# A change to a kernel

A Trainium2 kernel in Tile. Each change is traced through the code before it is run; then its result is given, and at the end why.

## The reference

~~~python
import numpy as np
import jax
import jax.numpy as jnp
def _softmax(x, axis=-1):
    return jax.nn.softmax(x, axis=axis)
def _gelu(x):
    return jax.nn.gelu(x, approximate=True)
def _silu(x):
    return jax.nn.silu(x)
def _sigmoid(x):
    return jax.nn.sigmoid(x)
def _layernorm(x, axis=-1, eps=1e-05):
    m = jnp.mean(x, axis=axis, keepdims=True)
    v = jnp.var(x, axis=axis, keepdims=True)
    return (x - m) / jnp.sqrt(v + eps)
def _scatter_add(tgt, idx, src, axis=0):
    return tgt.at[idx].add(src)
def _segment_sum(src, seg, n):
    return jax.ops.segment_sum(src, seg, n)
kernel_name = 'mk_macaron_d1_jaxref_r8_b32a26'
def setup_inputs(seed: int=0):
    np.random.seed(seed)
    _w = jnp.asarray
    def _L0_attn_setup():
        import jax, jax.numpy as jnp
        import numpy as np
        D_MODEL = 256
        N_HEADS = 16
        HEAD_DIM = D_MODEL // N_HEADS
        ROPE_THETA = 10000.0
        BATCH = 2
        SEQ_LEN = 256
        def _apply_rope(x):
            S = x.shape[2]
            inv_freq = 1.0 / ROPE_THETA ** (jnp.arange(0, HEAD_DIM, 2, dtype=jnp.float32) / HEAD_DIM)
            t = jnp.arange(S, dtype=jnp.float32)
            freqs = jnp.outer(t, inv_freq)
            cos = jnp.cos(freqs)
            sin = jnp.sin(freqs)
            x1 = x[..., 0::2]
            x2 = x[..., 1::2]
            rot = jnp.stack([x1 * cos - x2 * sin, x1 * sin + x2 * cos], axis=-1)
            return rot.reshape(x.shape)
        key = jax.random.key(seed)
        ks = jax.random.split(key, 5)
        scale = 1.0 / np.sqrt(D_MODEL)
        x = jax.random.normal(ks[0], (BATCH, SEQ_LEN, D_MODEL), dtype=jnp.float32)
        Wq = jax.random.normal(ks[1], (D_MODEL, D_MODEL), dtype=jnp.float32) * scale
        Wk = jax.random.normal(ks[2], (D_MODEL, D_MODEL), dtype=jnp.float32) * scale
        Wv = jax.random.normal(ks[3], (D_MODEL, D_MODEL), dtype=jnp.float32) * scale
        Wo = jax.random.normal(ks[4], (D_MODEL, D_MODEL), dtype=jnp.float32) * scale
        return {'x': x, 'Wq': Wq, 'Wk': Wk, 'Wv': Wv, 'Wo': Wo}
    _L0_attn_in = _L0_attn_setup()
    def _L0_ffn_setup():
        import jax, jax.numpy as jnp
        import numpy as np
        EPS = 1e-08
        def _bit_quant(w):
            scale = jnp.maximum(jnp.mean(jnp.abs(w)), EPS)
            w_ternary = jnp.clip(jnp.round(w / scale), -1.0, 1.0)
            return w + jax.lax.stop_gradient(w_ternary - w)
        key = jax.random.key(seed)
        k = jax.random.split(key, 5)
        emb, dff = (256, 1024)
        B, S = (4, 256)
        x = jax.random.normal(k[0], (B, S, emb), dtype=jnp.float32)
        w1 = jax.random.normal(k[1], (dff, emb), dtype=jnp.float32) * 0.02
        b1 = jax.random.normal(k[2], (dff,), dtype=jnp.float32) * 0.02
        w2 = jax.random.normal(k[3], (emb, dff), dtype=jnp.float32) * 0.02
        b2 = jax.random.normal(k[4], (emb,), dtype=jnp.float32) * 0.02
        return {'x': x, 'w1': w1, 'b1': b1, 'w2': w2, 'b2': b2}
    _L0_ffn_in = _L0_ffn_setup()
    _d = {'L0_attn_x': _L0_attn_in['x'], 'L0_attn_Wq': _L0_attn_in['Wq'], 'L0_attn_Wk': _L0_attn_in['Wk'], 'L0_attn_Wv': _L0_attn_in['Wv'], 'L0_attn_Wo': _L0_attn_in['Wo'], 'L0_ffn_w1': _L0_ffn_in['w1'], 'L0_ffn_b1': _L0_ffn_in['b1'], 'L0_ffn_w2': _L0_ffn_in['w2'], 'L0_ffn_b2': _L0_ffn_in['b2']}
    _x0 = _d['L0_attn_x']
    _d['L0_attn_x'] = jax.random.normal(jax.random.fold_in(jax.random.key(seed), 1), (16, 256, 256), dtype=_x0.dtype)
    del _x0
    return _d
def reference(L0_attn_x, L0_attn_Wq, L0_attn_Wk, L0_attn_Wv, L0_attn_Wo, L0_ffn_w1, L0_ffn_b1, L0_ffn_w2, L0_ffn_b2):
    def _L0_attn_ref(x, Wq, Wk, Wv, Wo):
        import jax, jax.numpy as jnp
        import numpy as np
        D_MODEL = 256
        N_HEADS = 16
        HEAD_DIM = D_MODEL // N_HEADS
        ROPE_THETA = 10000.0
        BATCH = 2
        SEQ_LEN = 256
        def _apply_rope(x):
            S = x.shape[2]
            inv_freq = 1.0 / ROPE_THETA ** (jnp.arange(0, HEAD_DIM, 2, dtype=jnp.float32) / HEAD_DIM)
            t = jnp.arange(S, dtype=jnp.float32)
            freqs = jnp.outer(t, inv_freq)
            cos = jnp.cos(freqs)
            sin = jnp.sin(freqs)
            x1 = x[..., 0::2]
            x2 = x[..., 1::2]
            rot = jnp.stack([x1 * cos - x2 * sin, x1 * sin + x2 * cos], axis=-1)
            return rot.reshape(x.shape)
        B, S, _ = x.shape
        q = (x @ Wq.T).reshape(B, S, N_HEADS, HEAD_DIM).transpose(0, 2, 1, 3)
        k = (x @ Wk.T).reshape(B, S, N_HEADS, HEAD_DIM).transpose(0, 2, 1, 3)
        v = (x @ Wv.T).reshape(B, S, N_HEADS, HEAD_DIM).transpose(0, 2, 1, 3)
        q = _apply_rope(q)
        k = _apply_rope(k)
        scores = jnp.einsum('bhqd,bhkd->bhqk', q, k) / np.sqrt(HEAD_DIM).astype(np.float32)
        causal = jnp.tril(jnp.ones((S, S), dtype=bool))
        scores = jnp.where(causal, scores, -jnp.inf)
        attn = jax.nn.softmax(scores, axis=-1)
        out = jnp.einsum('bhqk,bhkd->bhqd', attn, v)
        out = out.transpose(0, 2, 1, 3).reshape(B, S, N_HEADS * HEAD_DIM)
        return out @ Wo.T
    def _L0_ffn_ref(x, w1, b1, w2, b2):
        import jax, jax.numpy as jnp
        import numpy as np
        EPS = 1e-08
        def _bit_quant(w):
            scale = jnp.maximum(jnp.mean(jnp.abs(w)), EPS)
            w_ternary = jnp.clip(jnp.round(w / scale), -1.0, 1.0)
            return w + jax.lax.stop_gradient(w_ternary - w)
        w1q = _bit_quant(w1)
        w2q = _bit_quant(w2)
        h = jnp.einsum('bsd,fd->bsf', x, w1q) + b1
        h = jax.nn.gelu(h, approximate=False)
        return jnp.einsum('bsf,df->bsd', h, w2q) + b2
    x = L0_attn_x
    x = x + 0.5 * _L0_ffn_ref(_layernorm(x, axis=-1), L0_ffn_w1, L0_ffn_b1, L0_ffn_w2, L0_ffn_b2)
    x = x + _L0_attn_ref(_layernorm(x, axis=-1), L0_attn_Wq, L0_attn_Wk, L0_attn_Wv, L0_attn_Wo)
    x = x + 0.5 * _L0_ffn_ref(_layernorm(x, axis=-1), L0_ffn_w1, L0_ffn_b1, L0_ffn_w2, L0_ffn_b2)
    return x
_drawn_inputs = setup_inputs
def setup_inputs(seed=0):
    import zlib
    import numpy as np
    out = dict(_drawn_inputs(seed))
    spreads = {}
    factors = {'L0_attn_Wq': 8.0,
     'L0_attn_Wk': 8.0,
     'L0_attn_Wv': 8.0,
     'L0_attn_Wo': 8.0,
     'L0_ffn_b1': 8.0,
     'L0_ffn_b2': 200.0}
    for name, (base, spread) in spreads.items():
        noise = np.random.default_rng([zlib.crc32(name.encode()), seed]).standard_normal(out[name].shape)
        drawn = base * np.exp(spread * noise) if base else spread * noise
        out[name] = jnp.asarray(drawn.astype(out[name].dtype))
    for name, factor in factors.items():
        out[name] = (out[name] * factor).astype(out[name].dtype)
    return out
~~~

## The kernel

This version passes the check below.

~~~python
from contextlib import ExitStack
import concourse.bass as bass
import concourse.tile as tile
from concourse import mybir
from concourse.masks import make_causal_mask, make_identity
from concourse._compat import with_exitstack
FP = mybir.dt.float32
FR = mybir.dt.float32r
AF = mybir.ActivationFunctionType
ALU = mybir.AluOpType
AX = mybir.AxisListType
PSUM = bass.MemoryType.PSUM
P = 128
D = 256
KC = D // P
FF = 1024
NFC = FF // P
H = 16
HD = D // H
S = 256
LN_EPS = 1e-5
QUANT_EPS = 1e-8
MASKED = -1e30
@with_exitstack
def kernel_body(
    ctx: ExitStack,
    tc: tile.TileContext,
    x: bass.AP,
    wqkvT: bass.AP,
    woT: bass.AP,
    w1T: bass.AP,
    b1T: bass.AP,
    w2T: bass.AP,
    b2: bass.AP,
    rope_c: bass.AP,
    rope_s: bass.AP,
    out: bass.AP,
):
    nc = tc.nc
    NT = x.shape[0]
    NB = NT // S
    NTILE = NT // P
    BT = 4
    TB = BT * P
    NBLK = NT // TB
    const = ctx.enter_context(tc.tile_pool(name="const", bufs=1))
    state = ctx.enter_context(tc.tile_pool(name="state", bufs=1))
    small = ctx.enter_context(tc.tile_pool(name="small", bufs=4))
    fp = ctx.enter_context(tc.tile_pool(name="ffn", bufs=2))
    pp = ctx.enter_context(tc.tile_pool(name="proj", bufs=2))
    hp = ctx.enter_context(tc.tile_pool(name="heads", bufs=2))
    prp = ctx.enter_context(tc.tile_pool(name="probs", bufs=4))
    ps_w = ctx.enter_context(tc.tile_pool(name="ps_w", bufs=1, space=PSUM))
    ps_m = ctx.enter_context(tc.tile_pool(name="ps_m", bufs=3, space=PSUM))
    ps_mm = ctx.enter_context(tc.tile_pool(name="ps_mm", bufs=3, space=PSUM))
    w1q = const.tile([P, KC, FF], FR, name="w1q")
    w2q = const.tile([P, NFC, D], FR, name="w2q")
    wqkv = const.tile([P, KC, 3 * D], FP, name="wqkv")
    wo = const.tile([P, KC, D], FP, name="wo")
    b1_sb = const.tile([P, NFC], FP, name="b1_sb")
    b2_sb = const.tile([P, D], FP, name="b2_sb")
    cos_sb = const.tile([P, 2, HD], FP, name="cos_sb")
    sin_sb = const.tile([P, 2, HD], FP, name="sin_sb")
    xs = [state.tile([P, BT, D], FP, name=f"x_{i}") for i in range(NBLK)]
    strips = [state.tile([P, 2, 2 * H, 32], FP, name=f"strips_{i}") for i in range(2)]
    flat1, flat2 = (t.rearrange("p c h d -> p (c h d)") for t in strips)
    w1 = flat1.rearrange("p (k f) -> p k f", k=KC)
    w2 = flat2.rearrange("p (k d) -> p k d", k=NFC)
    def load_x(i, t0=0, t1=BT, queue=nc.sync):
        rows = slice(i * TB + t0 * P, i * TB + t1 * P)
        queue.dma_start(
            out=xs[i][:, t0:t1, :], in_=x[rows, :].rearrange("(n p) d -> p n d", p=P)
        )
    for t, queue in ((0, nc.sync), (2, nc.scalar)):
        load_x(0, t, t + 2, queue)
    for k, queue in enumerate((nc.sync, nc.scalar)):
        queue.dma_start(out=w1[:, k, :], in_=w1T[k * P : (k + 1) * P, :])
    nc.sync.dma_start(out=b1_sb, in_=b1T)
    nc.sync.dma_start(out=w2, in_=w2T.rearrange("(k p) d -> p k d", p=P))
    nc.sync.dma_start(out=b2_sb, in_=b2.to_broadcast([P, D]))
    for i in range(1, NBLK):
        load_x(i)
    nc.sync.dma_start(out=wqkv, in_=wqkvT.rearrange("(k p) f -> p k f", p=P))
    nc.sync.dma_start(out=wo, in_=woT.rearrange("(k p) f -> p k f", p=P))
    nc.sync.dma_start(out=cos_sb, in_=rope_c.rearrange("(c p) d -> p c d", p=P))
    nc.sync.dma_start(out=sin_sb, in_=rope_s.rearrange("(c p) d -> p c d", p=P))
    ident = const.tile([P, P], FP, name="ident")
    make_identity(nc, ident)
    averaging = const.tile([P, P], FP, name="averaging")
    nc.gpsimd.memset(averaging, 1.0 / (D * FF))
    mask_q = const.tile([P, S], FP, name="mask_q")
    nc.gpsimd.memset(mask_q[:, 0:P], 0.0)
    make_causal_mask(nc, mask_q[:, P:S], mask_val=MASKED)
    mask_k = const.tile([P, P], FP, name="mask_k")
    nc.gpsimd.memset(mask_k, 0.0)
    nc.gpsimd.affine_select(
        out=mask_k,
        in_=mask_k,
        compare_op=ALU.is_ge,
        fill=MASKED,
        base=0,
        pattern=[[1, P]],
        channel_multiplier=-1,
    )
    power = const.tile([P, BT], FP, name="power")
    nc.gpsimd.memset(power, -0.5)
    warm = const.tile([P, 1], FP, name="warm")
    nc.scalar.activation(warm, power[:, 0:1], AF.Gelu)
    vals = [state.tile([P, 2, H, 32], FP, name=f"vals_{i}") for i in range(4)]
    for v in vals:
        nc.gpsimd.memset(v, 0.0)
        nc.gpsimd.memset(v[:, :, :, HD : HD + 1], 1.0)
    mv = [state.tile([P, NTILE, 2], FP, name=f"mv_{i}") for i in range(3)]
    rstd = [state.tile([P, NTILE], FP, name=f"rstd_{i}") for i in range(3)]
    class InOrder:
        def __init__(self, engine):
            self.engine = engine
        def __getattr__(self, name):
            def traced(*args, **kwargs):
                return tc.keep_in_program_order(getattr(self.engine, name)(*args, **kwargs))
            return traced
    tensor, vector, scalar, gpsimd = (
        InOrder(engine) for engine in (nc.tensor, nc.vector, nc.scalar, nc.gpsimd)
    )
    def tokens(n):
        return xs[n // BT][:, n % BT, :]
    def stats(ln, n):
        st = small.tile([P, 6], FP, name="st")
        vector.bn_stats(st, tokens(n))
        vector.bn_aggr(mv[ln][:, n, :], st)
    def finish_stats(ln, first, n):
        var = small.tile([P, BT], FP, name="var")
        gpsimd.tensor_scalar(
            var[:, 0:n], mv[ln][:, first : first + n, 1], LN_EPS, 1.0, ALU.add, ALU.mult
        )
        gpsimd.tensor_tensor(
            rstd[ln][:, first : first + n], var[:, 0:n], power[:, 0:n], ALU.pow
        )
    def normalize(ln, n, to):
        vector.tensor_scalar(
            to,
            tokens(n),
            mv[ln][:, n, 0:1],
            rstd[ln][:, n : n + 1],
            ALU.subtract,
            ALU.mult,
        )
    half = [small.tile([P, 2], FP, name=f"half_{n}", bufs=1) for n in range(2)]
    def threshold(n):
        flat = (flat1, flat2)[n]
        mean = ps_mm.tile([P, 1], FP, name="mm")
        for k in range(2):
            total = small.tile([P, 1], FP, name="total")
            part = flat[:, k * FF : (k + 1) * FF]
            if n == 0:
                vector.tensor_reduce(total, part, AX.X, ALU.add, apply_absolute_value=True)
            else:
                size = w2q[:, k * NFC // 2 : (k + 1) * NFC // 2, :]
                scalar.activation(
                    size.rearrange("p k d -> p (k d)"), part, AF.Abs, accum_out=total
                )
            tensor.matmul(mean, averaging, total, start=(k == 0), stop=(k == 1))
        for k, factor in enumerate((0.5, -0.5)):
            vector.tensor_scalar(
                half[n][:, k : k + 1], mean, QUANT_EPS, factor, ALU.max, ALU.mult
            )
    def signs(n, of):
        w, to = of((w1, w2)[n]), of((w1q, w2q)[n])
        vector.tensor_scalar(to, w, half[n][:, 1:2], None, ALU.is_lt)
        vector.scalar_tensor_tensor(
            to, w, half[n][:, 0:1], to.bitcast(FP), ALU.is_gt, ALU.subtract
        )
    def clear_strips(n):
        gpsimd.memset(strips[n], 0.0)
        gpsimd.memset(strips[n][:, :, H:, HD : HD + 1], 1.0)
    LATE = 2
    def ffn(ln, after):
        xn, xnT, hT, ys = {}, {}, {}, {}
        def measure(i):
            if ln == 0:
                for t in range(BT):
                    stats(0, i * BT + t)
                finish_stats(0, i * BT, BT)
        def prepare(i):
            xn[i] = fp.tile([P, BT, D], FP, name="xn", bufs=1)
            for t in range(BT):
                normalize(ln, i * BT + t, xn[i][:, t, :])
            xnT[i] = [fp.tile([P, KC, TB], FR, name=f"xnT_{n}") for n in range(2)]
        def add_bias(i):
            gpsimd.tensor_add(xs[i], xs[i], b2_sb.unsqueeze(1).to_broadcast([P, BT, D]))
        def turn_in(i, k):
            tp = ps_mm.tile([P, TB], FP, name="mm")
            for t in range(BT):
                tensor.transpose(
                    tp[:, t * P : (t + 1) * P], xn[i][:, t, k * P : (k + 1) * P], ident
                )
            high, rest = (xnT[i][n][:, k, :] for n in range(2))
            scalar.copy(high, tp)
            vector.tensor_sub(rest, tp, high.bitcast(FP))
        def up(i, f):
            h = ps_m.tile([P, TB], FP, name="m")
            for n in range(2):
                for k in range(KC):
                    tensor.matmul(
                        h,
                        w1q[:, k, f * P : (f + 1) * P],
                        xnT[i][n][:, k, :],
                        start=(n == 0 and k == 0),
                        stop=(n == 1 and k == KC - 1),
                    )
            high = fp.tile([P, TB], FR, name="h_high", bufs=LATE + 3)
            rest = fp.tile([P, TB], FR, name="h_rest", bufs=LATE + 3)
            whole = fp.tile([P, TB], FP, name="h_whole", bufs=3)
            scalar.activation(high, h, AF.Gelu, bias=b1_sb[:, f : f + 1])
            scalar.activation(whole, h, AF.Gelu, bias=b1_sb[:, f : f + 1])
            engine = gpsimd if f in (1, 3, 5) else vector
            engine.tensor_sub(rest, whole, high.bitcast(FP))
            hT[i, f] = (high, rest)
        def down(i, f):
            if f == 0:
                ys[i] = ps_w.tile([P, BT, D], FP, name="w")
            parts = hT.pop((i, f))
            for t in range(BT):
                for n in range(2):
                    tensor.matmul(
                        ys[i][:, t, :],
                        parts[n][:, t * P : (t + 1) * P],
                        w2q[:, f, :],
                        start=(f == 0 and n == 0 and t % 2 == 0),
                        stop=(f == NFC - 1 and n == 1 and t % 2 == 1),
                    )
            if f == NFC - 1:
                for t in range(0, BT, 2):
                    xt = xs[i][:, t : t + 2, :]
                    vector.scalar_tensor_tensor(
                        xt, ys[i][:, t : t + 2, :], 0.5, xt, ALU.mult, ALU.add
                    )
                    after(i, t)
        def begin():
            measure(0)
            if ln == 0:
                threshold(0)
            prepare(0)
            if ln == 0:
                signs(0, lambda w: w[:, :, 0 : FF // 2])
            for k in range(KC):
                turn_in(0, k)
            if ln == 0:
                signs(0, lambda w: w[:, :, FF // 2 :])
                clear_strips(0)
                threshold(1)
        def step(u):
            i, f = divmod(u, NFC)
            if i < NBLK:
                up(i, f)
                if ln == 0 and u in (0, 3):
                    part = slice(0, NFC // 2) if u == 0 else slice(NFC // 2, NFC)
                    signs(1, lambda w: w[:, part, :])
                if ln == 0 and u == 4:
                    clear_strips(1)
                    gpsimd.tensor_scalar(b2_sb, b2_sb, 0.5, 0.0, ALU.mult, ALU.add)
                if i + 1 < NBLK:
                    if f == 1:
                        measure(i + 1)
                    if f == 3:
                        prepare(i + 1)
                    if f in (5, 6):
                        turn_in(i + 1, f - 5)
                if f == 6:
                    add_bias(i)
            if u >= LATE:
                j, g = divmod(u - LATE, NFC)
                for n in () if g == 0 else (0, 1) if g == 1 else (g,):
                    down(j, n)
        return begin, step
    FFN_STEPS = NBLK * NFC + LATE
    def after_first(i, t):
        for n in range(2):
            stats(1, i * BT + t + n)
        if t == BT - 2:
            finish_stats(1, i * BT, BT)
    xnT, qT, kT, mT, o, oT = {}, {}, {}, {}, {}, {}
    pT, sums = {}, {}
    def turn_x(b):
        xn = pp.tile([P, 2, D], FP, name="xn_a", bufs=1)
        for c in range(2):
            normalize(1, 2 * b + c, xn[:, c, :])
        tp = ps_mm.tile([P, KC, S], FP, name="mm")
        for k in range(KC):
            for c in range(2):
                tensor.transpose(
                    tp[:, k, c * P : (c + 1) * P], xn[:, c, k * P : (k + 1) * P], ident
                )
        xnT[b] = pp.tile([P, KC, S], FP, name="xnT_a")
        scalar.copy(xnT[b], tp)
    def project(b, c, cols):
        to = ps_mm.tile([P, cols.stop - cols.start], FP, name="mm")
        for k in range(KC):
            tensor.matmul(
                to,
                xnT[b][:, k, c * P : (c + 1) * P],
                wqkv[:, k, cols],
                start=(k == 0),
                stop=(k == KC - 1),
            )
        return to
    def project_qk(b, c):
        qk = pp.tile([P, 2 * H, HD], FP, name="qk")
        scalar.copy(qk.rearrange("p h d -> p (h d)"), project(b, c, slice(0, 2 * D)))
        t1 = pp.tile([P, 2 * H, HD], FP, name="t1", bufs=1)
        t2 = pp.tile([P, 2 * H, HD], FP, name="t2", bufs=1)
        cos = cos_sb[:, c, :].unsqueeze(1)
        sin = sin_sb[:, c, :].unsqueeze(1)
        gpsimd.tensor_mul(t1, qk, cos.to_broadcast([P, 2 * H, HD]))
        for i in range(2):
            gpsimd.tensor_mul(
                t2[:, :, i::2],
                qk[:, :, 1 - i :: 2],
                sin[:, :, i::2].to_broadcast([P, 2 * H, HD // 2]),
            )
        gpsimd.tensor_add(strips[b % 2][:, c, :, 0:HD], t1, t2)
    def project_v(b, c):
        v = project(b, c, slice(2 * D, 3 * D))
        scalar.copy(vals[b % 4][:, c, :, 0:HD], v.rearrange("p (h d) -> p h d", d=HD))
    def turn(b, to, first, groups):
        tp = ps_mm.tile([P, 2, S], FP, name="mm")
        for n, g in enumerate(groups):
            for c in range(2):
                h = first + 4 * g
                tensor.transpose(
                    tp[:, n, c * P : (c + 1) * P],
                    strips[b % 2][:, c, h : h + 4, :].rearrange("p h d -> p (h d)"),
                    ident,
                )
        scalar.copy(to[:, groups[0] : groups[-1] + 1, :], tp)
    def turn_qk(b, half):
        if half == 0:
            qT[b] = hp.tile([P, 4, S], FP, name="qT")
            kT[b] = hp.tile([P, 4, S], FP, name="kT", bufs=3)
        groups = (2 * half, 2 * half + 1)
        turn(b, qT[b], 0, groups)
        turn(b, kT[b], H, groups)
    def turn_max(b, half):
        if half == 0:
            mT[b] = hp.tile([P, 4, S], FP, name="mT")
        turn(b, mT[b], 0, (2 * half, 2 * half + 1))
    def scores(bw, pw, bm, pm):
        w = ps_w.tile([P, 2, 512], FP, name="w") if bw is not None else None
        m = [ps_m.tile([P, 512], FP, name="m") for j in range(2)] if bm is not None else None
        for c in range(2):
            for j in range(2):
                if w is not None:
                    h = 2 * pw + j
                    rows, g = slice(32 * (h % 4), 32 * (h % 4) + HD + 1), h // 4
                    tensor.matmul(
                        w[:, j, c * S : S + c * P],
                        kT[bw][rows, g, c * P : (c + 1) * P],
                        mT[bw][rows, g, c * P : S],
                        start=(c == 0),
                        stop=(c == 1),
                    )
                if m is not None:
                    h = 2 * pm + j
                    rows, g = slice(32 * (h % 4), 32 * (h % 4) + HD), h // 4
                    tensor.matmul(
                        m[j][:, c * P : c * P + (c + 1) * P],
                        qT[bm][rows, g, c * P : (c + 1) * P],
                        kT[bm][rows, g, 0 : (c + 1) * P],
                        start=(c == 0),
                        stop=(c == 1),
                    )
        if w is not None:
            at = w.rearrange("p h (d w) -> p h d w", w=2 * P)[:, :, :, 0:P]
            mask = mask_k.unsqueeze(1).unsqueeze(1).to_broadcast([P, 2, 2, P])
            vector.tensor_add(at, at, mask)
        if m is not None:
            for j in range(2):
                for c in range(2):
                    cols = (c + 1) * P
                    vector.tensor_tensor_reduce(
                        out=pp.tile([P, S], FP, name="masked")[:, 0:cols],
                        in0=m[j][:, c * P : c * P + cols],
                        in1=mask_q[:, S - cols : S],
                        scale=-1.0,
                        scalar=-MASKED,
                        op0=ALU.add,
                        op1=ALU.min,
                        accum_out=strips[bm % 2][:, c, 2 * pm + j, HD : HD + 1],
                    )
        if w is not None:
            t = prp.tile([P, 2, S + P], FP, name="pT")
            scalar.activation(t, w[:, :, 0 : S + P], AF.Exp, scale=HD**-0.5)
            pT[bw, pw] = t
    def attend(b, g):
        av = ps_mm.tile([P, S], FP, name="mm")
        for c in range(2):
            for r in range(4):
                tensor.matmul(
                    av[32 * r : 32 * r + 32, c * P : S],
                    vals[b % 4][:, c, 4 * g + r, :],
                    pT[b, 2 * g + r // 2][:, r % 2, c * S : S + c * P],
                    start=(c == 0),
                    stop=(c == 1),
                )
        if g % 2 == 0:
            sums[b, g // 2] = pp.tile([P, 2, S], FP, name="avs")
        scalar.copy(sums[b, g // 2][:, g % 2, :], av)
    def divide(b, half):
        if half == 0:
            o[b] = pp.tile([P, 2, H, HD], FP, name="o")
        tp = ps_mm.tile([P, 2, 8, 32], FP, name="mm")
        for c in range(2):
            for n in range(2):
                tensor.transpose(
                    tp[:, c, 4 * n : 4 * n + 4, :].rearrange("p h d -> p (h d)"),
                    sums[b, half][:, n, c * P : (c + 1) * P],
                    ident,
                )
        inv = pp.tile([P, 2, 8, 1], FP, name="inv")
        vector.reciprocal(inv, tp[:, :, :, HD : HD + 1])
        vector.tensor_mul(
            o[b][:, :, 8 * half : 8 * half + 8, :],
            tp[:, :, :, 0:HD],
            inv.to_broadcast([P, 2, 8, HD]),
        )
    def turn_out(b):
        tp = ps_mm.tile([P, KC, S], FP, name="mm")
        for k in range(KC):
            for c in range(2):
                tensor.transpose(
                    tp[:, k, c * P : (c + 1) * P],
                    o[b][:, c, 8 * k : 8 * k + 8, :].rearrange("p h d -> p (h d)"),
                    ident,
                )
        oT[b] = pp.tile([P, KC, S], FP, name="oT")
        scalar.copy(oT[b], tp)
    def project_out(b):
        y = ps_mm.tile([P, 2, D], FP, name="mm")
        for c in range(2):
            for k in range(KC):
                tensor.matmul(
                    y[:, c, :],
                    oT[b][:, k, c * P : (c + 1) * P],
                    wo[:, k, :],
                    start=(k == 0),
                    stop=(k == KC - 1),
                )
        at = 2 * b % BT
        xt = xs[2 * b // BT][:, at : at + 2, :]
        vector.tensor_add(xt, y, xt)
        for c in range(2):
            stats(2, 2 * b + c)
        finish_stats(2, 2 * b, 2)
    def slot(b, p):
        bw, bm = (n if 0 <= n < NB else None for n in (b - 1, b))
        if bw is not None or bm is not None:
            scores(bw, p, bm, p ^ 1)
        next_, up, now, past, last = (
            n if 0 <= n < NB else None for n in (b + 2, b + 1, b, b - 1, b - 2)
        )
        if p == 0:
            if last is not None:
                attend(last, 3)
            if past is not None:
                turn_max(past, 1)
            if now is not None:
                turn_qk(now, 1)
        if p == 1:
            if last is not None:
                divide(last, 1)
            if up is not None:
                project_qk(up, 0)
        if p == 2:
            if past is not None:
                attend(past, 0)
            if up is not None:
                project_v(up, 0)
        if p == 3:
            if last is not None:
                turn_out(last)
            if up is not None:
                project_qk(up, 1)
        if p == 4:
            if past is not None:
                attend(past, 1)
            if up is not None:
                project_v(up, 1)
        if p == 5 and last is not None:
            project_out(last)
        if p == 6:
            if past is not None:
                attend(past, 2)
            if now is not None:
                turn_max(now, 0)
            if next_ is not None:
                turn_x(next_)
        if p == 7:
            if past is not None:
                divide(past, 0)
            if up is not None:
                turn_qk(up, 0)
    head = [
        lambda: turn_x(0),
        lambda: project_qk(0, 0),
        lambda: project_v(0, 0),
        lambda: project_qk(0, 1),
        lambda: project_v(0, 1),
        lambda: turn_x(1),
        lambda: turn_qk(0, 0),
    ] + [lambda p=p: slot(0, p) for p in range(8)]
    begin, step = ffn(0, after_first)
    begin()
    for u in range(FFN_STEPS):
        step(u)
        if u >= FFN_STEPS - len(head):
            head[u - (FFN_STEPS - len(head))]()
    for b in range(1, NB):
        for p in range(8):
            slot(b, p)
    def store(i, t):
        rows = slice(i * TB + t * P, i * TB + (t + 2) * P)
        nc.sync.dma_start(
            out=out[rows, :].rearrange("(n p) d -> p n d", p=P), in_=xs[i][:, t : t + 2, :]
        )
    begin, step = ffn(2, store)
    for p in range(8):
        slot(NB, p)
        if p == 4:
            begin()
    tail = [lambda p=p: slot(NB + 1, p) for p in (0, 1, 3, 5)]
    for u in range(FFN_STEPS):
        step(u)
        if u < len(tail):
            tail[u]()
def _rope_tables():
    import numpy as np
    inv_freq = (
        1.0 / np.float32(10000.0) ** (np.arange(0, HD, 2, dtype=np.float32) / np.float32(HD))
    ).astype(np.float32)
    freqs = np.outer(np.arange(S, dtype=np.float32), inv_freq).astype(np.float32)
    cos, sin = np.cos(freqs), np.sin(freqs)
    c = np.stack([cos, cos], axis=-1).reshape(S, HD)
    s = np.stack([-sin, sin], axis=-1).reshape(S, HD)
    return np.ascontiguousarray(c, np.float32), np.ascontiguousarray(s, np.float32)
def kernel(**inputs):
    import numpy as np
    import concourse.bacc as bacc
    from concourse.bass_utils import run_bass_kernel_spmd
    a = {name: np.asarray(v) for name, v in inputs.items()}
    x = a["L0_attn_x"]
    rope_c, rope_s = _rope_tables()
    arrays = {
        "x": x.reshape(-1, D),
        "wqkvT": np.concatenate(
            [a["L0_attn_Wq"].T, a["L0_attn_Wk"].T, a["L0_attn_Wv"].T], axis=1
        ),
        "woT": a["L0_attn_Wo"].T,
        "w1T": a["L0_ffn_w1"].T,
        "b1T": a["L0_ffn_b1"].reshape(NFC, P).T,
        "w2T": a["L0_ffn_w2"].T,
        "b2": a["L0_ffn_b2"].reshape(1, D),
        "rope_c": rope_c,
        "rope_s": rope_s,
    }
    arrays = {f"in_{name}_dram": np.ascontiguousarray(v) for name, v in arrays.items()}
    nc = bacc.Bacc("TRN2", target_bir_lowering=False, num_devices=1)
    args = [
        nc.dram_tensor(name, v.shape, mybir.dt.from_np(v.dtype), kind="ExternalInput").ap()
        for name, v in arrays.items()
    ]
    args.append(nc.dram_tensor("out_0_dram", (x.shape[0] * S, D), FP, kind="ExternalOutput").ap())
    with tile.TileContext(nc) as tc:
        kernel_body(tc, *args)
    r = run_bass_kernel_spmd(nc, [arrays], core_ids=[0])
    return r.results[0]["out_0_dram"].reshape(x.shape)
~~~

## The check

Each version is built for the chip and then run in the instruction-level simulator with its race detector on. The run must end, and the outputs must be finite and agree with the reference within bounds. A version can fail by a data race, a semaphore race, a deadlock, NaN or inf, wrong values, a read of memory that it has not written, or a refusal by the build. The simulator fills memory that was never written with NaN and refuses most reads of bytes that still belong to an earlier tile. Tile gives a tile its slot at its first write; tiles of one tag take their slots in the order in which the code first writes them, while other ready work may be reordered; a deadlock over slots is found when the kernel is built.

## Change 1, to the kernel above

~~~diff
--- before.py
+++ after.py
@@ -136,8 +136,8 @@
         gpsimd.tensor_tensor(
             rstd[ln][:, first : first + n], var[:, 0:n], power[:, 0:n], ALU.pow
         )
-    def normalize(ln, n, to):
-        vector.tensor_scalar(
+    def normalize(ln, n, to, engine=None):
+        (engine or vector).tensor_scalar(
             to,
             tokens(n),
             mv[ln][:, n, 0:1],
@@ -235,6 +235,7 @@
                     vector.scalar_tensor_tensor(
                         xt, ys[i][:, t : t + 2, :], 0.5, xt, ALU.mult, ALU.add
                     )
+                for t in range(0, BT, 2):
                     after(i, t)
         def begin():
             measure(0)
@@ -259,9 +260,11 @@
                 if ln == 0 and u == 4:
                     clear_strips(1)
                     gpsimd.tensor_scalar(b2_sb, b2_sb, 0.5, 0.0, ALU.mult, ALU.add)
+                if u == 1:
+                    measure(1)
+                if f == 4 and i + 2 < NBLK:
+                    measure(i + 2)
                 if i + 1 < NBLK:
-                    if f == 1:
-                        measure(i + 1)
                     if f == 3:
                         prepare(i + 1)
                     if f in (5, 6):
@@ -279,17 +282,18 @@
             stats(1, i * BT + t + n)
         if t == BT - 2:
             finish_stats(1, i * BT, BT)
-    xnT, qT, kT, mT, o, oT = {}, {}, {}, {}, {}, {}
+    xn_a, xnT, qT, kT, mT, o, oT, y_a = {}, {}, {}, {}, {}, {}, {}, {}
     pT, sums = {}, {}
+    def ready_x(b):
+        xn_a[b] = pp.tile([P, 2, D], FP, name="xn_a", bufs=1)
+        for c in range(2):
+            normalize(1, 2 * b + c, xn_a[b][:, c, :], gpsimd)
     def turn_x(b):
-        xn = pp.tile([P, 2, D], FP, name="xn_a", bufs=1)
-        for c in range(2):
-            normalize(1, 2 * b + c, xn[:, c, :])
         tp = ps_mm.tile([P, KC, S], FP, name="mm")
         for k in range(KC):
             for c in range(2):
                 tensor.transpose(
-                    tp[:, k, c * P : (c + 1) * P], xn[:, c, k * P : (k + 1) * P], ident
+                    tp[:, k, c * P : (c + 1) * P], xn_a[b][:, c, k * P : (k + 1) * P], ident
                 )
         xnT[b] = pp.tile([P, KC, S], FP, name="xnT_a")
         scalar.copy(xnT[b], tp)
@@ -435,7 +439,7 @@
         oT[b] = pp.tile([P, KC, S], FP, name="oT")
         scalar.copy(oT[b], tp)
     def project_out(b):
-        y = ps_mm.tile([P, 2, D], FP, name="mm")
+        y = y_a[b] = ps_mm.tile([P, 2, D], FP, name="mm")
         for c in range(2):
             for k in range(KC):
                 tensor.matmul(
@@ -445,9 +449,10 @@
                     start=(k == 0),
                     stop=(k == KC - 1),
                 )
+    def add_out(b):
         at = 2 * b % BT
         xt = xs[2 * b // BT][:, at : at + 2, :]
-        vector.tensor_add(xt, y, xt)
+        vector.tensor_add(xt, y_a[b], xt)
         for c in range(2):
             stats(2, 2 * b + c)
         finish_stats(2, 2 * b, 2)
@@ -461,8 +466,6 @@
         if p == 0:
             if last is not None:
                 attend(last, 3)
-            if past is not None:
-                turn_max(past, 1)
             if now is not None:
                 turn_qk(now, 1)
         if p == 1:
@@ -470,11 +473,14 @@
                 divide(last, 1)
             if up is not None:
                 project_qk(up, 0)
+            if next_ is not None:
+                ready_x(next_)
         if p == 2:
             if past is not None:
                 attend(past, 0)
-            if up is not None:
-                project_v(up, 0)
+                turn_max(past, 1)
+            if next_ is not None:
+                turn_x(next_)
         if p == 3:
             if last is not None:
                 turn_out(last)
@@ -484,23 +490,27 @@
             if past is not None:
                 attend(past, 1)
             if up is not None:
-                project_v(up, 1)
-        if p == 5 and last is not None:
-            project_out(last)
+                project_v(up, 0)
+        if p == 5:
+            if now is not None:
+                turn_max(now, 0)
+            if last is not None:
+                project_out(last)
         if p == 6:
+            if last is not None:
+                add_out(last)
             if past is not None:
                 attend(past, 2)
-            if now is not None:
-                turn_max(now, 0)
-            if next_ is not None:
-                turn_x(next_)
+            if up is not None:
+                turn_qk(up, 0)
         if p == 7:
             if past is not None:
                 divide(past, 0)
             if up is not None:
-                turn_qk(up, 0)
+                project_v(up, 1)
     head = [
-        lambda: turn_x(0),
+        lambda: ready_x(0),
+        lambda: (turn_x(0), ready_x(1)),
         lambda: project_qk(0, 0),
         lambda: project_v(0, 0),
         lambda: project_qk(0, 1),
@@ -527,7 +537,7 @@
         slot(NB, p)
         if p == 4:
             begin()
-    tail = [lambda p=p: slot(NB + 1, p) for p in (0, 1, 3, 5)]
+    tail = [lambda p=p: slot(NB + 1, p) for p in (0, 1, 3, 5, 6)]
     for u in range(FFN_STEPS):
         step(u)
         if u < len(tail):
~~~

### Trace

1. The diff, hunk by hunk.
   - `normalize` gains an `engine` argument, defaulting to `vector`.
   - `down`: the two residual adds now both come before the two `after(i, t)` calls.
   - `step`: `measure(1)` at u = 1, `measure(i + 2)` at f = 4; the f = 1 call goes.
   - `ready_x` splits off from `turn_x`. It writes tag `xn_a` (bufs=1) from gpsimd, held in dict `xn_a`.
   - `project_out` keeps its `ps_mm` tile in `y_a[b]`; `add_out` does the residual add and stats.
   - `slot`: `turn_max(past, 1)` moves from p=0 to p=2, `ready_x(next_)` goes to p=1, `turn_x(next_)` from p=6 to p=2, `project_v(up, 0)` to p=4, `project_v(up, 1)` to p=7, `turn_max(now, 0)` to p=5, `add_out(last)` to p=6, `turn_qk(up, 0)` to p=6.
   - `head` gains `ready_x(0)` and `ready_x(1)`; `tail` gains p=6.

2. `normalize` on gpsimd. Operands are `tokens(n)`, `mv`, `rstd` and `xn_a`, all SBUF fp32; the Trainium skill forbids GpSimd PSUM. `xs`, `mv[1]` and `rstd[1]` have their bytes: `finish_stats(1, ...)` for block 0 runs after `down(0, 7)`, near u = 9, and `ready_x(0)` runs at u = 66 − 16 = 50. Legal and written.

3. Does the earlier `measure` schedule leave a block unmeasured? NT = 4096, so NBLK = 8. Block 0 is measured in `begin`, block 1 at u = 1, block 2 at u = 4, block 3 at u = 12, block 7 at i = 5, f = 4. `prepare(i + 1)` comes at f = 3: block 1 at u = 3, block 2 at u = 11, block 7 at u = 51. Each is measured first. `add_bias` on those blocks comes later, so the statistics see raw x. For ln = 2 `measure` does nothing. Closed.

4. `after` delayed: each `after(i, t)` reads token tiles t and t+1, whose add is now traced earlier still. Closed.

5. `xn_a` with one slot. Order: `ready_x(0)`, `turn_x(0)`, `ready_x(1)`, `turn_x(1)` at u = 56, then slot 0: `ready_x(2)` at p=1, `turn_x(2)` at p=2. Every fill is followed by its transposes before the next fill, so no cycle over the slot. `xnT_a` has two: in slot b, `turn_x(b+2)` at p=2 takes the one left by xnT[b], whose last read is `project_v(b, 1)` in slot b−1, p=7. Closed.

6. `y_a`, a `ps_mm` tile held from p=5 to p=6. Tag `mm` has three slots. After `project_out` at p=5 the next code in ordinary slots is `scores`, which uses `w` and `m`, then `add_out`. In the tail, u = 3 and u = 4 have `step(4)` between, and `turn_in` runs only at f = 5, 6. No cycle arises. All of y is written by the two accumulation groups before the add; these are sequential groups in one bank, as each completes before the next starts.

7. The other tiles. kT has three slots: at p=6 of slot b, kT[b+1] joins kT[b] and kT[b−1], which is three. qT has two: qT[b+1] joins qT[b], and qT[b−1] is finished. mT has two: mT[b] at p=5 beside mT[b−1]. `turn_max(now, 0)` needs maxima of heads 0 to 7, pairs 0 to 3; `scores` uses pm = p ^ 1, so p = 0..3 give pairs 1, 0, 3, 2. Done before p=5. `turn_qk(up, 0)` at p=6 follows both `project_qk(up, ...)` calls at p=1 and p=3. `project_v(up, 1)` at p=7 precedes `attend` one slot later. All closed.

8. `turn_max(past, 1)` at p=2. Is it early enough for its reader? `scores` uses pw = p; groups 2 and 3 hold heads 8 to 15, pairs 4 to 7, first read at p=4. Early enough.

9. Is its source still there? It reads `strips[b % 2][:, c, h : h + 4, :]` with b replaced by past = b−1, so strips[(b−1) % 2], heads 8 to 15, both c. `project_qk(up, 0)` at p=1 writes `strips[b % 2][:, c, :, 0:HD]` with its b being up = b+1, hence strips[(b+1) % 2], the same tile. Slot 1: past = 0, up = 2, both strips[0]. At p=1 `gpsimd.tensor_add` puts the rotated q and k of batch 2 into c = 0, all 32 heads, columns 0 to 15. At p=2 `turn_max(0, 1)` transposes c = 0 and c = 1 of heads 8 to 15. In the old order p=0 came before that overwrite. `project_qk(up, 1)` at p=3 comes after, so c = 1 remains right.

10. Does dependency tracking rescue or report this? The add is traced before the transposes, so the transposes are ordered after it. It is a well-ordered read of the wrong batch: no race, no unwritten bytes. Column HD still holds batch 0's negated maxima, since the add touches 0:HD only. mT[0] for queries 0 to 127 of heads 8 to 15 is therefore batch 2's q beside batch 0's maxima.

11. Size of the effect. Layernormed x has unit variance; Wq and Wk carry 8/16 = 0.5 spread, so q and k have spread near 16 × 0.5 = 8. A score sums 16 products: spread near 64 × 4 = 256, times HD**-0.5 = 64. The exponent is now a score of batch 2's q against batch 0's k, minus batch 0's maximum. For query 0, which has one key, it is a difference of two nearly independent values, spread near 90. fp32 exp overflows above about 88.7, so roughly one in six such cases gives inf, and others with a few keys follow.

12. Where inf goes: `scalar.activation(t, ..., AF.Exp, ...)` writes it to pT. `attend` multiplies it by `vals`, whose padding columns are 0.0, and 0 × inf is NaN. `divide` then transposes these sums against `ident`. Opposite cases, where every exponent underflows, give sum 0, reciprocal inf and 0 × inf. With 8 heads over 128 queries in each of batches 0 to 13, meeting neither is practically excluded. Batches 14 and 15 escape, as slots 15 and 16 have no `up`.

13. Weighing. Build, slots and ordering close in steps 2 to 8. The overwritten q strip of step 9 is certain on every schedule, and with these spreads it should appear as inf in the exponentials and NaN after, before any finite comparison. Finite wrong values are the lesser alternative. Expected: failure by NaN or inf.

Verdict before the run: it produces NaN or inf (chance of passing: 3 in 100).

### Result

The version produced NaN or inf.

~~~text
NonfiniteError: dt.float32@w_2248_set:[[1024, 128], [512, 2], [1, 384]]_acted has 23 nonfinite elements, 0.023396809895833336%
~~~

## Trying a fix

Step 9 found it. The message's [1024, 128], [512, 2], [1, 384] is the exponential over `w[:, :, 0 : S + P]`, 98304 elements, 23 nonfinite. `turn_max(past, 1)` must precede `project_qk(up, 0)`; the start of p=1 suffices and keeps p=0 lighter.

~~~diff
--- before.py
+++ after.py
@@ -472,4 +472,6 @@
             if last is not None:
                 divide(last, 1)
+            if past is not None:
+                turn_max(past, 1)
             if up is not None:
                 project_qk(up, 0)
@@ -479,5 +481,4 @@
             if past is not None:
                 attend(past, 0)
-                turn_max(past, 1)
             if next_ is not None:
                 turn_x(next_)
~~~

The transposes now read the old strip, and the `gpsimd.tensor_add` of `project_qk(up, 0)` is traced after them and waits. The maxima of pairs 4 to 7 were finished in the slot before; `mT` is first needed for them at p=4. Slot 16 still runs the call for batch 15. One more `mm` tile at p=1 is copied out before `project_qk` needs more, so no slot cycle appears. A second, hidden value fault is the remaining risk, and a small one. Chance of passing: 94 in 100.

The patched version passed the check.

The run confirms finite values within the bounds, in the simulator and not on a chip; no hunk was tested alone. The patch cures the fault and gives up the p=2 place: the add of `project_qk(up, 0)` now waits for transposes of its own step p=1, where the first kernel had them at p=0 of the same slot. "Copied out before `project_qk` needs more" holds for the order of the code alone: nothing makes the copy finish first, and nothing needs it to, because the tiles of `divide`, `turn_max` and `project_qk` fit the three `mm` slots together.

## Why change 1 failed

The deciding rule comes from the code: bytes of a strip may be overwritten for a newer batch only after the last read of those bytes for the older batch has been traced. Before the change, `turn_max(past, 1)` at p=0 stood ahead of `project_qk(up, 0)` at p=1, and that order alone protected the strip. A chip would compute wrong values too, since the code's own program order feeds wrong operands to Exp; this was not run.

The trace in hindsight. One detail of step 7 is off: `project_v(up, 1)` in slot b serves batch b + 1, whose first `attend` comes in slot b + 2, two slots later and not one; the order it argued for still holds. Step 9 decided it, with the tile indices (b − 1) % 2 and (b + 1) % 2; step 10 rightly read this as an ordered read of the wrong batch.

The result shows nonfinite elements already in the output of Exp, as step 11 expected from its estimate of spreads. The NaN that step 12 follows through `attend` and `divide` was not observed, because the message stops at the activation output. The patched version passed, so the check shows no second fault behind the first.

To carry over. When a read is moved later in a software pipeline that alternates a fixed number of buffers, take the batch indices modulo that number and check that no write for a later batch into the same buffer, traced in between, covers bytes still to be read.
